# A change to a kernel

A Trainium2 kernel in Tile for eight cores. Each change is traced through the code before it is run; then its result is given, and at the end why.

## The inputs

From the reference program:

~~~python
kernel_name = 'mk_sandwich_d1_jaxref_r4_9863d5'
~~~

The reference program's inputs, by name, type and shape, before any split over the cores:

~~~text
L0_attn_hidden_states: bfloat16 [2, 2048, 1024]
L0_attn_w_qkv: bfloat16 [1536, 1024]
L0_attn_b_qkv: bfloat16 [1536]
L0_attn_w_dense: bfloat16 [1024, 1024]
L0_attn_b_dense: bfloat16 [1024]
L0_ffn_W_base: bfloat16 [1024, 1024]
L0_ffn_b_base: bfloat16 [1024]
L0_ffn_W_router: bfloat16 [8, 1024]
L0_ffn_A: bfloat16 [8, 16, 1024]
L0_ffn_B: bfloat16 [8, 1024, 16]
~~~

## The kernel

This version passes the check below. Parts that the changes do not touch are left out, as marked.

~~~python
import functools
import itertools
import numpy as np
import ml_dtypes
from concourse import mybir
import concourse.bass as bass
from concourse.masks import make_identity
ACT = mybir.ActivationFunctionType
ALU = mybir.AluOpType
F32 = mybir.dt.float32
BF = mybir.dt.bfloat16
ALL8 = ("core_a", "core_b", "hbm")
EPS = 1e-5
SM_SCALE = 1.0 / 32.0
PACE = 1.1, 0.8
WARM = 0.5
SAFE_LO, SAFE_HI = 1e-25, 1e25
def input_shard_spec():
    return {
        "L0_attn_hidden_states": ("core_a", None, None),
        "L0_attn_w_qkv": (None, ALL8),
        "L0_attn_w_dense": (None, ("core_a", "core_b")),
        "L0_ffn_W_base": (None, ALL8),
        "L0_ffn_W_router": (None, ALL8),
        "L0_ffn_A": (None, None, ALL8),
        "L0_ffn_B": (None, ALL8, None),
    }
def _rope_table():
    inv = (1.0 / 1000000.0 ** (np.arange(0, 32, 2, dtype=np.float32) / 32)).astype(np.float32)
    d = np.arange(128) % 32
    tab = np.zeros((4, 128, 2, 512), np.float32)
    for c in range(4):
        tok = ((4 * np.arange(8)[:, None] + c) * 64 + np.arange(64)[None, :]).reshape(-1).astype(np.float32)
        ang = (tok[None, :] * inv[d % 16][:, None]).astype(np.float32)
        tab[c, :, 0] = np.cos(ang)
        tab[c, :, 1] = np.where(d < 16, -1.0, 1.0)[:, None] * np.sin(ang)
    return tab.reshape(4, 128, 2, 4, 128).transpose(0, 1, 3, 2, 4).astype(ml_dtypes.bfloat16)
def _consts():
    t = np.zeros((128, 320), np.float32)
    for k in range(128):
        t[k, k] = 1.0
        t[k, 128 + (k ^ 16)] = 1.0
        t[k, 256 + k % 64 + 1 : 320] = -1e30
    return t.astype(ml_dtypes.bfloat16)
def _select():
    t = np.zeros((16, 8, 128), np.float32)
    for g in range(8):
        t[g, g] = 1.0
        t[8 + g, g] = 1.0
    return t.astype(ml_dtypes.bfloat16)
def kernel(tc, ins, outs):
    nc = tc.nc
    x_in = ins["L0_attn_hidden_states"]
    w_qkv, b_qkv = ins["L0_attn_w_qkv"], ins["L0_attn_b_qkv"]
    w_dense, b_dense = ins["L0_attn_w_dense"], ins["L0_attn_b_dense"]
    W_base, b_base = ins["L0_ffn_W_base"], ins["L0_ffn_b_base"]
    W_router, A_in, B_in = ins["L0_ffn_W_router"], ins["L0_ffn_A"], ins["L0_ffn_B"]
    out = outs[0]
    G = [list(range(8))]
    pid_sp = nc.sync.partition_id()
    pid_dv = nc.vector.partition_id()
    rope_dram = nc.inline_tensor(_rope_table(), name="rope_tab")
    const_dram = nc.inline_tensor(_consts(), name="const_tab")
    sel_dram = nc.inline_tensor(_select(), name="sel_tab")
    c_sp = nc.sync.snap(pid_sp % 4)
    c_dv = nc.vector.snap(pid_dv % 4)
    b4_sp = nc.sync.snap(pid_sp // 4 * 4)
    b4_dv = nc.vector.snap(pid_dv // 4 * 4)
    VG = nc.dram_tensor("vgather", [8, 9, 64, 264], BF)
    OB = [nc.dram_tensor("ogather%d" % t, [8, 128, 1024], BF) for t in range(4)]
    with (
        tc.tile_pool(name="const", bufs=1) as cst,
        tc.tile_pool(name="wts", bufs=1) as wts,
        tc.tile_pool(name="work", bufs=2) as wk,
        tc.tile_pool(name="pp", bufs=4) as ppool,
        tc.tile_pool(name="small", bufs=3) as sm,
        tc.tile_pool(name="psS", bufs=2, space=bass.MemoryType.PSUM) as psS,
        tc.tile_pool(name="psV", bufs=2, space=bass.MemoryType.PSUM) as psV,
        tc.tile_pool(name="psO", bufs=1, space=bass.MemoryType.PSUM) as psO,
    ):
        WKV = wts.tile([128, 8, 512], BF, name="WKV")
        WQ = wts.tile([128, 8, 1024], BF, name="WQ")
        WD = wts.tile([128, 8, 1024], BF, name="WD")
        WF = wts.tile([128, 8, 1288], BF, name="WF")
        KG = wts.tile([128, 72, 2, 64], BF, name="KG")
        KGv = KG[:].rearrange("p (r b) h k -> p r b (h k)", r=8)
        FL = wts.tile([128, 8, 16], BF, name="FL")
        shared = [WKV[:], WQ[:], WD[:], WF[:], KG[:], FL[:], VG[:]] + [o[:] for o in OB]
        with tc.collective(replica_groups=G, shared_outs=shared, sems=22) as cc:
            sems = list(cc.sems)
            def bcast(dst, src, pattern, *acq):
                s = sems.pop(0)
                inc = cc.remote_dma_broadcast_einops(dst, src, remote_sem=s, repeat=pattern)
                cc.wait_inc(s, inc, acquire=list(acq))
            warm_in = cst.tile([1, 8], F32, name="warm_in")
            ctab = cst.tile([128, 320], BF, name="ctab")
            ident, perm, cmask = ctab[:, 0:128], ctab[:, 128:256], ctab[:, 256:320]
            w_nat = wts.tile([96, 16, 128], BF, name="w_nat")
            wv = w_qkv[:, :].rearrange("(k e p) f -> p e k f", k=8, e=2)
            wnv = w_nat[:].rearrange("p (k e) f -> p e k f", e=2)
            nc.scalar.dma_start(out=wnv[:, 1], in_=wv[:, 1])
            nc.scalar.dma_start(out=ctab[:], in_=const_dram[:, :])
            nc.vector.memset(warm_in[:], 0.0)
            nc.scalar.activation(out=warm_in[:], in_=warm_in[:], func=ACT.Exp)
            xt = wts.tile([128, 4, 1024], BF, name="xt")
            xv = x_in[0].rearrange("(t jj c i) f -> c jj i t f", c=4, i=64, jj=2)
            def load_x(lo, hi):
                for jj in range(2):
                    nc.sync.dma_start(
                        out=xt[jj * 64 : jj * 64 + 64, lo:hi, :],
                        in_=xv[bass.ds(c_sp, 1), jj, :, lo:hi].rearrange("c i t f -> (c i) t f"),
                    )
            zero = cst.tile([64, 264], BF, name="zero")
            nc.gpsimd.memset(zero[:], 0.0)
# ... lines 115 to 117 left out
            brow = cst.tile([12, 128], BF, name="brow")
# ... lines 119 to 121 left out
            bv = cst.tile([1, 256], BF, name="bv")
# ... lines 123 to 126 left out
            ones1 = cst.tile([1, 128], BF, name="ones1")
            nc.gpsimd.memset(ones1[:], 1.0)
            onesb = cst.tile([128, 128], BF, name="onesb")
            nc.gpsimd.memset(onesb[:], 1.0)
            euler = cst.tile([128, 1], F32, name="euler")
            nc.gpsimd.memset(euler[:], float(np.e))
            mhalf = cst.tile([128, 1], F32, name="mhalf")
            nc.gpsimd.memset(mhalf[:], -0.5)
            iota8 = cst.tile([128, 8], F32, name="iota8")
# ... lines 136 to 138 left out
            def banks(*tags):
                turn = itertools.cycle(tags)
                def get(dt_, n):
                    tag = next(turn)
                    t_ = (psV if tag == "acc" else psO).tile([128, 512], F32, tag=tag, name="p_" + tag)
                    return t_[:].bitcast(dt_)[:, :n] if dt_ != F32 else t_[:, :n]
                get.skip = lambda: next(turn)
                return get
            bank_a, bank_b, bank_all = banks("oA"), banks("oB"), banks("oA", "oB", "acc", "acc")
            def stage(n):
                return wk.tile([128, 1288], BF, tag="stage", name="stage", bufs=3)[:, :n]
            order = tc.manual_schedule()
            order.__enter__()
            def warm(n, pool=psV, tag="acc"):
                ps = pool.tile([128, 512 if pool is psV else 1024], F32, tag=tag, name="warm")
                for _ in range(n):
                    nc.tensor.matmul(ps[:, 0:320], lhsT=ident, rhs=ctab[:], start=True, stop=True)
            ptw = [None, None]
            for e in (1, 0):
                ptw[e] = psS.tile([128, 1024], F32, tag="S", name="ptw")[:].bitcast(BF)[:, 0:1024]
# ... lines 159 to 173 left out
            rope = cst.tile([128, 4, 2, 128], BF, name="rope")
            def load_rope(lo, hi):
                nc.sync.dma_start(
                    out=rope[:, lo:hi], in_=rope_dram[bass.ds(c_sp, 1), :, lo:hi].rearrange("c p t s i -> (c p) t s i")
                )
            def behind(src_, *dsts):
                for dst in dsts:
                    nc.vector.tensor_scalar(out=dst, in0=src_, scalar1=0.0, scalar2=None, op0=ALU.mult)
# ... lines 182 to 184 left out
            biasT = cst.tile([128, 10], F32, name="biasT")
            pt = bank_a(BF, 1024)
            nc.tensor.transpose(pt[:, 0:12], brow[:], ident[0:12, 0:12])
            bsrc = pt[:, 0:12].rearrange("p (h s) -> p h s", h=2)
# ... lines 189 to 194 left out
            def rstd_of(mv):
                r = sm.tile([128, 1], F32, tag="rstd", name="rstd")
                ve = sm.tile([128, 1], F32, tag="ve", name="ve")
                nc.vector.tensor_scalar(out=ve[:], in0=mv[:, 1:2], scalar1=EPS, scalar2=None, op0=ALU.add)
                nc.gpsimd.tensor_tensor(out=r[:], in0=ve[:], in1=mhalf[:], op=ALU.pow)
                return r
            def stats():
                return sm.tile([128, 2, 6], F32, tag="st", name="st")
            def moments(st):
                mv = sm.tile([128, 2], F32, tag="mv", name="mv")
                nc.vector.bn_aggr(out=mv[:], in_=st[:].rearrange("p a b -> p (a b)"))
                return mv[:, 0:1], rstd_of(mv)
            def scaled(dst, src, mr):
                nc.vector.tensor_scalar(
                    out=dst, in0=src, scalar1=mr[0], scalar2=mr[1][:], op0=ALU.subtract, op1=ALU.mult
                )
            def half(n):
                return slice(n * 512, n * 512 + 512)
            def transposed(dst, src, pt, act=False):
                for n in range(2):
                    for k in range(4 * n, 4 * n + 4):
                        nc.tensor.transpose(pt[:, k * 128 : k * 128 + 128], src[:, k * 128 : k * 128 + 128], ident)
                    if act:
                        d = dst[:, 4 * n : 4 * n + 4].rearrange("p k c -> p (k c)")
                        if n == 0:
                            nc.scalar.copy(out=d, in_=pt[:, half(n)])
                        else:
                            nc.vector.tensor_copy(out=d, in_=pt[:, half(n)])
                if not act:
                    nc.vector.tensor_copy(out=dst.rearrange("p k c -> p (k c)"), in_=pt)
            class Rope:
                def __init__(self, dst3, ps, bias_cols, nblk, t, act):
                    self.dst3, self.ps, self.nblk, self.t = dst3, ps, nblk, t
                    self.qb = wk.tile([128, 512], BF, tag="qb", name="qb")[:, : 128 * nblk]
# ... lines 229 to 234 left out
                    else:
                        nc.vector.tensor_tensor(
                            out=self.blocks(self.qb),
                            in0=self.blocks(ps),
                            in1=bias_cols.unsqueeze(2).broadcast_to([128, nblk, 128]),
                            op=ALU.add,
                        )
                def blocks(self, a):
                    return a.rearrange("p (b t) -> p b t", b=self.nblk)
                def turn(self):
                    nblk = self.nblk
                    qs = wk.tile([128, 512], BF, tag="qs", name="qs", bufs=1)[:, : 128 * nblk]
                    nc.vector.stream_shuffle(out=qs, in_=self.qb, mask=[d ^ 16 for d in range(32)])
                    t1 = wk.tile([128, 512], BF, tag="t1", name="t1", bufs=1)[:, : 128 * nblk]
                    t2 = wk.tile([128, 512], BF, tag="t2", name="t2", bufs=1)[:, : 128 * nblk]
                    cos = rope[:, self.t, 0].unsqueeze(1).broadcast_to([128, nblk, 128])
                    sin = rope[:, self.t, 1].unsqueeze(1).broadcast_to([128, nblk, 128])
                    nc.vector.tensor_tensor(out=self.blocks(t1), in0=self.blocks(self.qb), in1=cos, op=ALU.mult)
                    nc.vector.tensor_tensor(out=self.blocks(t2), in0=self.blocks(qs), in1=sin, op=ALU.mult)
                    four = lambda a: a.rearrange("p (b j q) -> p b j q", b=nblk, j=2)
                    nc.vector.tensor_tensor(out=self.dst3, in0=four(t1), in1=four(t2), op=ALU.add)
            VGf = VG[:, :, :, :].rearrange("r b p f -> (r b) p f")
            src_dv, src_sp = [], []
# ... lines 258 to 264 left out
            row3 = nc.sync.snap((b4_sp + 3) * 9)
            sent, turned = set(), set()
            xnT, Kd, Vd = {}, {}, {}
            KX = wts.tile([128, 2, 2, 64], BF, name="KX")
            VX56 = wts.tile([128, 264], BF, name="VX56")
            VX7 = wts.tile([128, 264], BF, name="VX7")
            def norm_stats(t):
                st = stats()
                for n in range(2):
                    nc.vector.bn_stats(out=st[:, n, :], in_=xt[:, t, half(n)])
                return moments(st)
            def norm_scale(t, mr):
                xn = wk.tile([128, 1024], BF, tag="xnx", name="xnx", bufs=1)
                scaled(xn[:], xt[:, t, :], mr)
                return xn
            def norm_turn(t, xn, ps, act=False):
                xT = wts.tile([128, 8, 128], BF, name="xnT%d" % t)
                transposed(xT[:], xn[:], ps(BF, 1024), act)
                xnT[t] = xT
            def piece(t, ps, act=False):
                xT = xnT[t]
                bank = ps(F32, 512)
                for h in range(2):
                    for k in range(8):
                        nc.tensor.matmul(
                            bank[:, h * 128 : h * 128 + 128],
                            lhsT=WKV[:, k, h * 128 : h * 128 + 128],
                            rhs=xT[:, k, :],
                            start=(k == 0),
                            stop=(k == 7),
                        )
                    yield 0.53
                kown = wk.tile([128, 2, 2, 64], BF, tag="kown", name="kown")
                kdst3 = kown[:].rearrange("p j h q -> p h j q")
                if act:
                    turn = Rope(kdst3, bank[:, 0:256], biasT[:, 8:10], 2, t, act)
                vps = ps(F32, 256) if act else bank[:, 256:512]
                for k in range(8):
                    nc.tensor.matmul(vps, lhsT=xT[:, k, :], rhs=WKV[:, k, 256:512], start=(k == 0), stop=False)
                    if k == 3:
                        if act:
                            turn.turn()
                        yield 0.53
                nc.tensor.matmul(vps, lhsT=ones1[:], rhs=bv[:], start=False, stop=True)
                yield 0.6
                if not act:
                    turn = Rope(kdst3, bank[:, 0:256], biasT[:, 8:10], 2, t, act)
                kdst = KGv[:, :, 1 + 2 * t : 3 + 2 * t, :].rearrange("p r b f -> p r (b f)")
                ksend = lambda: bcast(kdst, kown[:].rearrange("p j h q -> p (j h q)"), "R p f -> S p R f", kdst)
                if act:
                    ksend()
                vown = wk.tile([128, 8, 33], BF, tag="vown", name="vown")
                nc.gpsimd.memset(vown[:, :, 32:33], 1.0)
                vsrc = vps.rearrange("p (k d) -> p k d", k=8)
                if act:
                    nc.scalar.copy(out=vown[:, :, 0:32], in_=vsrc)
                else:
                    nc.vector.tensor_copy(out=vown[:, :, 0:32], in_=vsrc)
                vdst = VG[:, 1 + 2 * t : 3 + 2 * t, :, :].rearrange("r b p f -> r (b p) f")
                if not act:
                    turn.turn()
                    ksend()
                bcast(vdst, vown[:].rearrange("p k d -> p (k d)"), "R p f -> S R p f", vdst)
                sent.add(t)
                return kown
            def gather_k(t):
                kd = wts.tile([128, 2, 2, 4, 64], BF, name="Kd%d" % t)
                for r in range(4):
                    nc.vector.tensor_copy(out=kd[:, :, :, r, :], in_=KG[:, bass.ds(src_dv[r] + 2 * t, 2)])
                for i in range(2):
                    Kd[2 * t + i] = kd[:, i]
                if t < 2:
                    nc.vector.tensor_copy(
                        out=KX[:, :, t, :],
                        in_=KG[:, bass.ds((b4_dv + 3) * 9 + 2 + 2 * t, 1)].rearrange("p b h k -> p (b h) k"),
                    )
            def gather_v(t):
                vd = wts.tile([128, 2, 2, 264], BF, name="Vd%d" % t)
# ... lines 343 to 355 left out
            bd_b = cst.tile([128, 1024], BF, name="bd_b")
            bb_b = cst.tile([128, 1024], BF, name="bb_b")
            nat = {}
            def load_tail():
                wd_nat = nat["wd_nat"] = wts.tile([128, 8, 2, 64], BF, name="wd_nat")
# ... lines 361 to 366 left out
                wb_nat = nat["wb_nat"] = wts.tile([128, 8, 128], BF, name="wb_nat")
                nc.sync.dma_start(out=wb_nat[:], in_=W_base[:, :].rearrange("(n p) d -> p n d", p=128))
                a_nat = nat["a_nat"] = wts.tile([128, 128], BF, name="a_nat")
                nc.sync.dma_start(out=a_nat[:], in_=A_in[:, :, :].rearrange("e r d -> (e r) d"))
                r_nat = nat["r_nat"] = wts.tile([8, 128], BF, name="r_nat")
                nc.sync.dma_start(out=r_nat[:], in_=W_router[:, :])
                bb_nat = nat["bb_nat"] = wts.tile([128, 8, 16], BF, name="bb_nat")
# ... lines 374 to 376 left out
            def tail_weights(ps):
                wd_nat, wb_nat, a_nat, r_nat, bb_nat = (nat[k] for k in ("wd_nat", "wb_nat", "a_nat", "r_nat", "bb_nat"))
                md = stage(1024)
                pt = ps(BF, 1024)
                for n in range(8):
                    nc.tensor.transpose(
                        pt[:, n * 128 : n * 128 + 128], wd_nat[:, n].rearrange("p k d -> p (k d)"), ident
                    )
                nc.vector.tensor_copy(out=md, in_=pt)
                yield 0.5
                bcast(WD[:], md, "R p f -> S p R f", WD[:])
                yield ("gap", 1)
                mf = stage(1288)
                pt = ps(BF, 1024)
                for n in range(8):
                    nc.tensor.transpose(pt[:, n * 128 : n * 128 + 128], wb_nat[:, n], ident)
                nc.vector.tensor_copy(out=mf[:, 0:1024], in_=pt)
                yield 0.5
                pt = ps(BF, 1024)
                nc.tensor.transpose(pt[:, 0:128], a_nat[:], ident)
                nc.tensor.transpose(pt[:, 128:136], r_nat[:], ident[0:8, 0:8])
                nc.tensor.transpose(pt[:, 136:264], bb_nat[:].rearrange("p e r -> p (e r)"), ident)
                nc.vector.tensor_copy(out=mf[:, 1024:1288], in_=pt[:, 0:264])
                yield 0.2
                bcast(WF[:], mf, "R p f -> S p R f", WF[:])
            QT = [wts.tile([128, 2, 2, 4, 64], BF, name="QT%d" % t) for t in range(4)]
            def project_half(t, h, ps, act=False):
                bank = ps(F32, 512)
                for blk in range(4):
                    c0 = (h * 4 + blk) * 128
                    for k in range(8):
                        nc.tensor.matmul(
                            bank[:, blk * 128 : blk * 128 + 128],
                            lhsT=WQ[:, k, c0 : c0 + 128],
                            rhs=xnT[t][:, k, :],
                            start=(k == 0),
                            stop=(k == 7),
                        )
                    yield 0.53
                turn = Rope(QT[t][:, :, h].rearrange("p j b q -> p b j q"), bank, biasT[:, 4 * h : 4 * h + 4], 4, t, act)
                turn.turn()
                turned.add((t, h))
            PX = [wts.tile([128, 1024], BF, name="PX%d" % u) for u in range(2)]
            REC = wts.tile([128, 16, 8], F32, name="REC")
            ctxT = {}
            def attention(slots, maxima=None):
                todo = []
                step = 0
                def flush(upto):
                    while todo and todo[0][0] <= upto:
                        todo.pop(0)[1]()
                for j in slots:
                    t, jj = j // 2, j % 2
                    if jj == 0:
                        ctxT[t] = wk.tile([128, 8, 128], BF, tag="ctxT", name="ctxT", bufs=4)
                    yield ("slot", j)
                    mrow = maxima(j) if maxima is not None else None
                    for u in range(2):
# ... lines 435 to 441 left out
                        for n, tl in enumerate(tiles):
                            if tl == "x6" and mrow is None:
                                part = (PX[u][64:128], VX56[64:128])
                            else:
# ... lines 446 to 462 left out
            def scores(j, u, tl, mrow):
                t, jj = j // 2, j % 2
                q = QT[t]
                S = psS.tile([128, 1024], F32, tag="S", name="S")
                krows = slice(0, 128)
                if mrow is None:
                    n = int(max(WARM - spent[0], 0.0) * 1950)
                    for lo in range(0, n, 512):
                        m = min(n - lo, 512)
                        nc.tensor.matmul(S[:, 0:m], lhsT=ident, rhs=WKV[:, 0, 0:m], start=True, stop=True)
                    spent[0] = max(spent[0] - WARM, 0.0)
                if mrow is not None and tl == "x" and j == 5:
                    krows = slice(0, 64)
                elif tl == "x6":
                    krows = slice(64, 128)
                last = mrow is None
                for h in range(2):
                    for bk in range(2):
# ... lines 481 to 483 left out
                        rhs = q[rows, jj, h].rearrange("p b q -> p (b q)")
                        if tl == "x" and j == 5 or tl == "x6":
                            mine = slice(64, 128) if tl == "x6" else slice(0, 64)
                            nc.tensor.matmul(o[mine], lhsT=KX[rows, h, 0, :], rhs=rhs, start=True, stop=last)
# ... lines 488 to 509 left out
                if mrow is not None:
                    nc.vector.tensor_scalar(
                        out=S[krows, :], in0=S[krows, :], scalar1=2000.0, scalar2=None, op0=ALU.min
                    )
                if tl == "x" and j == 5 and mrow is None:
                    P = PX[u]
                elif tl == (j, 0):
                    P = ppool.tile([128, 1024], BF, tag="Pd", name="Pd", bufs=2)
                else:
                    P = ppool.tile([128, 1024], BF, tag="P", name="P")
                nc.scalar.activation(out=P[krows, :], in_=S[krows, :], func=ACT.Exp, scale=SM_SCALE)
                if tl == (j, 0):
# ... lines 522 to 529 left out
                    )
                if tl == "x" and j == 5:
                    return P[0:64], VX56[0:64]
                if tl == "x6":
# ... lines 534 to 537 left out
            class Group:
                def __init__(self, j, u, count):
                    self.j, self.u, self.count, self.n = j, u, count, 0
                    self.bank = None
                def weigh(self, P, V):
                    if self.bank is None:
                        self.bank = psV.tile([128, 512], F32, tag="acc", name="acc")
                        self.acc = self.bank[:, 0:264].rearrange("p (g d) -> p g d", g=8)
                    for h in range(2):
                        for bk in range(2):
                            kv = 4 * h + 2 * self.u + bk
                            for p in range(2):
                                c0 = bk * 512 + h * 256 + p * 128
                                nc.tensor.matmul(
                                    self.acc[:, h * 4 + bk * 2 + p, :],
                                    lhsT=P[:, c0 : c0 + 128],
                                    rhs=V[:, kv * 33 : kv * 33 + 33],
                                    start=(self.n == 0 and h == 0 and bk == 0 and p == 0),
                                    stop=(self.n == self.count - 1),
                                    skip_group_check=True,
                                )
                    self.n += 1
                def normalise(self):
                    rec = REC[:, 2 * self.j + self.u, :].unsqueeze(2)
                    nc.vector.reciprocal(out=rec, in_=self.acc[:, :, 32:33])
                    self.cn = wk.tile([128, 8, 32], BF, tag="cn", name="cn")
                    nc.vector.tensor_tensor(
                        out=self.cn[:], in0=self.acc[:, :, 0:32], in1=rec.broadcast_to([128, 8, 32]), op=ALU.mult
                    )
                def transpose(self):
                    t, jj = self.j // 2, self.j % 2
                    pt = self.bank[:, 264:392].bitcast(BF)
                    cf = self.cn[:].rearrange("p g d -> p (g d)")
                    for h in range(2):
                        nc.tensor.transpose(pt[:, h * 128 : h * 128 + 128], cf[:, h * 128 : h * 128 + 128], ident)
                    dst = ctxT[t][:].rearrange("p (h u e) t -> p u h e t", h=2, u=2)[:, self.u]
                    nc.vector.tensor_copy(
                        out=dst[:, :, :, jj * 64 : jj * 64 + 64], in_=pt.rearrange("p (h e q) -> p h e q", h=2, e=2)
                    )
                    done.add((self.j, self.u))
            done, SEL, spent = set(), [None], [0.0]
            def row_maxima(j):
                t, jj = j // 2, j % 2
                out_ = []
                for u in range(2):
                    mneg = sm.tile([128, 8], F32, tag="mneg", name="mneg")
                    for bk in range(2):
                        rows = slice(32 * (2 * u + bk), 32 * (2 * u + bk) + 32)
                        for h in range(2):
                            for p in range(2):
                                g = bk * 4 + h * 2 + p
                                lq = QT[t][rows, jj, h, 2 * p : 2 * p + 2, :].rearrange("p e q -> p (e q)")
                                S = psS.tile([128, 1024], F32, tag="S", name="S")
# ... lines 591 to 600 left out
                                m2 = sm.tile([128, 2], F32, tag="m2", name="m2")
# ... lines 602 to 604 left out
                                if j >= 5:
                                    n0, vm = {5: (1, VMX[:, 0:64]), 6: (1, VMX[:, 64:128]), 7: (2, VMX[:, 128:256])}[j]
                                    o = bank_a(F32, 64 * n0)
                                    rk = KX[rows, h, 0:n0, :].rearrange("p n k -> p (n k)")
                                    nc.tensor.matmul(o, lhsT=lq, rhs=rk, start=True, stop=False)
# ... lines 610 to 615 left out
                    mhl = sm.tile([128, 16], BF, tag="mhl", name="mhl")
# ... lines 617 to 620 left out
                    mT = sm.tile([16, 128], BF, tag="mT", name="mT")
# ... lines 622 to 624 left out
            def route(hp):
                lg = sm.tile([128, 136], F32, tag="lg", name="lg", bufs=2)
                nc.vector.tensor_copy(out=lg[:], in_=hp)
                mx = sm.tile([128, 8], F32, tag="mx", name="mx")
                ix = sm.tile([128, 8], mybir.dt.uint32, tag="ix", name="ix")
                nc.vector.max_with_indices(mx[:], ix[:], lg[:, 128:136])
                df = sm.tile([128, 1], F32, tag="df", name="df")
                nc.vector.tensor_tensor(out=df[:], in0=mx[:, 1:2], in1=mx[:, 0:1], op=ALU.subtract)
                ee = sm.tile([128, 1], F32, tag="ee", name="ee")
                nc.gpsimd.tensor_tensor(out=ee[:], in0=euler[:], in1=df[:], op=ALU.pow)
                ixf = sm.tile([128, 2], F32, tag="ixf", name="ixf")
                nc.vector.tensor_copy(out=ixf[:], in_=ix[:, 0:2])
                yield ("gap", 2)
                ep = sm.tile([128, 1], F32, tag="ep", name="ep")
                nc.vector.tensor_scalar(out=ep[:], in0=ee[:], scalar1=1.0, scalar2=0.5, op0=ALU.add, op1=ALU.mult)
                ww = sm.tile([128, 2], F32, tag="ww", name="ww")
                nc.vector.reciprocal(out=ww[:, 0:1], in_=ep[:])
                nc.vector.tensor_tensor(out=ww[:, 1:2], in0=ww[:, 0:1], in1=ee[:], op=ALU.mult)
                g1 = sm.tile([128, 8], F32, tag="g1", name="g1")
                g2 = sm.tile([128, 8], F32, tag="g2", name="g2")
                for g, n in ((g1, 0), (g2, 1)):
# ... lines 646 to 648 left out
                    )
                nc.vector.tensor_tensor(out=g1[:], in0=g1[:], in1=g2[:], op=ALU.add)
                hw = sm.tile([128, 128], BF, tag="hw", name="hw", bufs=2)
                nc.vector.tensor_tensor(
# ... lines 653 to 658 left out
            def post(t, fin, ps_):
                y = wk.tile([128, 1024], BF, tag="y", name="y")
                st = stats()
                for n in range(2):
                    ps = ps_(F32, 512)
                    for k in range(8):
                        nc.tensor.matmul(ps, lhsT=ctxT[t][:, k, :], rhs=WD[:, k, half(n)], start=(k == 0), stop=(k == 7))
                        if k % 2:
                            yield 0.53
                    nc.vector.tensor_tensor(out=y[:, half(n)], in0=ps, in1=bd_b[:, half(n)], op=ALU.add)
                    nc.vector.bn_stats(out=st[:, n, :], in_=y[:, half(n)])
                    yield ("gap", n)
                mr = moments(st)
                yield ("gap", 2)
                yn = wk.tile([128, 1024], BF, tag="yn", name="yn")
                scaled(yn[:], y[:], mr)
                x1 = wk.tile([128, 1024], BF, tag="x1", name="x1")
                nc.vector.tensor_tensor(out=x1[:], in0=yn[:], in1=xt[:, t, :], op=ALU.add)
                yield ("gap", 1)
                st = stats()
                for n in range(2):
                    nc.vector.bn_stats(out=st[:, n, :], in_=x1[:, half(n)])
                mr = moments(st)
                yield ("gap", 3)
                xn = wk.tile([128, 1024], BF, tag="xn", name="xn")
                scaled(xn[:], x1[:], mr)
                yield ("gap", 2)
                xT = wk.tile([128, 8, 128], BF, tag="x1T", name="x1T")
                transposed(xT[:], xn[:], ps_(BF, 1024))
                yield 0.5
                yield ("gap", 2)
                hp = ps_(F32, 136)
                for k in range(8):
# ... lines 692 to 695 left out
                y2 = wk.tile([128, 1024], BF, tag="y", name="y")
                st = stats()
                for n in range(2):
                    ps = ps_(F32, 512)
                    for k in range(8):
                        nc.tensor.matmul(ps, lhsT=xT[:, k, :], rhs=WF[:, k, half(n)], start=(k == 0), stop=False)
                        if k % 2:
                            yield 0.53
                        if n == 0 and k == 5:
                            hw = run(gate)
                    if n == 0:
                        yield ("hold", 1)
                        pt = ps_(BF, 128)
                        nc.tensor.transpose(pt, hw[:], ident)
                        hwT = sm.tile([128, 128], BF, tag="hwT", name="hwT", bufs=2)
                        nc.vector.tensor_copy(out=hwT[:], in_=pt)
                        ps_.skip()
                        yield ("hold", 2)
                    nc.tensor.matmul(ps, lhsT=hwT[:], rhs=WF[:, 4 * n : 4 * n + 4, 1160:1288], start=False, stop=True)
                    nc.vector.tensor_tensor(out=y2[:, half(n)], in0=ps, in1=bb_b[:, half(n)], op=ALU.add)
                    nc.vector.bn_stats(out=st[:, n, :], in_=y2[:, half(n)])
                    yield 0.27
                yield ("gap", 1)
                mr = moments(st)
                yield ("gap", 2)
                yn = wk.tile([128, 1024], BF, tag="yn", name="yn")
                scaled(yn[:], y2[:], mr)
                fin.append(wk.tile([128, 1024], BF, tag="fin", name="fin", bufs=1))
                nc.vector.tensor_tensor(out=fin[0][:], in0=yn[:], in1=x1[:], op=ALU.add)
            early_dense = []
            def dense_part(u):
                for n in range(2):
                    for k in range(8):
                        if k // 2 % 2 == u:
                            nc.tensor.matmul(
                                early_dense[n], lhsT=ctxT[3][:, k, :], rhs=WD[:, k, half(n)], start=(k == 0), stop=False
                            )
                        if k % 4 == 3 - 2 * (1 - u):
                            yield 0.53
                    if u == 1:
                        nc.tensor.matmul(early_dense[n], lhsT=ones1[:], rhs=bd_b[0:1, half(n)], start=False, stop=True)
            def start_dense(ps):
                while any(th.parts for th in threads[:-1]) or not {(6, 0), (6, 1), (7, 0)} <= done:
                    yield ("gap", 1)
                early_dense.extend(ps(F32, 512) for n in range(2))
                yield from dense_part(0)
            def post_last(t, fin, between):
                ps_all = banks("acc", "acc")
                def shift_of(mr):
                    b = sm.tile([128, 1], F32, tag="shift", name="shift")
                    nc.vector.tensor_scalar(
                        out=b[:], in0=mr[0], scalar1=mr[1][:], scalar2=-1.0, op0=ALU.mult, op1=ALU.mult
                    )
                    return b
                st = stats()
                if not early_dense:
                    S = psS.tile([128, 1024], F32, tag="S", name="S")
                    early_dense.extend(S[:, half(n)] for n in range(2))
                    run(dense_part(0))
                D = early_dense
                run(dense_part(1))
                for n in range(2):
                    nc.vector.bn_stats(out=st[:, n, :], in_=D[n])
                yield 1.9
                warm(14)
                mr = moments(st)
                z = wk.tile([128, 1024], BF, tag="y", name="y")
                st = stats()
                for n in range(2):
                    nc.vector.scalar_tensor_tensor(
                        out=z[:, half(n)], in0=D[n], scalar=mr[1][:], in1=xt[:, t, half(n)], op0=ALU.mult, op1=ALU.add
                    )
                    nc.vector.bn_stats(out=st[:, n, :], in_=z[:, half(n)])
                b1 = shift_of(mr)
                mr = moments(st)
                warm(14)
                yield 1.9
                xn = wk.tile([128, 1024], BF, tag="xn", name="xn")
                for n in range(2):
                    scaled(xn[:, half(n)], z[:, half(n)], mr)
                xT = wk.tile([128, 8, 128], BF, tag="x1T", name="x1T")
                transposed(xT[:], xn[:], ps_all(BF, 1024), act=True)
                hp = ps_all(F32, 136)
                for k in range(8):
                    nc.tensor.matmul(hp, lhsT=xT[:, k, :], rhs=WF[:, k, 1024:1160], start=(k == 0), stop=(k == 7))
                S = psS.tile([128, 1024], F32, tag="S", name="S")
                for n in range(2):
                    for k in range(8):
                        nc.tensor.matmul(S[:, half(n)], lhsT=xT[:, k, :], rhs=WF[:, k, half(n)], start=(k == 0), stop=False)
                    nc.tensor.matmul(S[:, half(n)], lhsT=ones1[:], rhs=bb_b[0:1, half(n)], start=False, stop=False)
                hw = yield from route(hp)
                x1 = wk.tile([128, 1024], BF, tag="x1", name="x1")
                nc.vector.tensor_scalar(out=x1[:], in0=z[:], scalar1=b1[:], scalar2=None, op0=ALU.add)
                between()
                pt = ps_all(BF, 128)
                nc.tensor.transpose(pt, hw[:], ident)
                hwT = sm.tile([128, 128], BF, tag="hwT", name="hwT", bufs=2)
                nc.vector.tensor_copy(out=hwT[:], in_=pt)
                st = stats()
                for n in range(2):
                    nc.tensor.matmul(
                        S[:, half(n)], lhsT=hwT[:], rhs=WF[:, 4 * n : 4 * n + 4, 1160:1288], start=False, stop=True
                    )
                    nc.vector.bn_stats(out=st[:, n, :], in_=S[:, half(n)])
                mr = moments(st)
                b2 = shift_of(mr)
                yn = wk.tile([128, 1024], BF, tag="yn", name="yn")
                f = wk.tile([128, 1024], BF, tag="fin", name="fin", bufs=1)
                nc.scalar.activation(
                    out=yn[:, half(1)], in_=S[:, half(1)], func=ACT.Identity, scale=mr[1][:], bias=b2[:]
                )
                nc.vector.scalar_tensor_tensor(
                    out=yn[:, half(0)], in0=S[:, half(0)], scalar=mr[1][:], in1=x1[:, half(0)], op0=ALU.mult, op1=ALU.add
                )
                nc.vector.tensor_scalar(out=f[:, half(0)], in0=yn[:, half(0)], scalar1=b2[:], scalar2=None, op0=ALU.add)
                nc.vector.tensor_tensor(out=f[:, half(1)], in0=yn[:, half(1)], in1=x1[:, half(1)], op=ALU.add)
                fin.append(f)
            def store(t):
                for b in range(2):
                    ov = out[b].rearrange("(j c i) f -> j c i f", c=4, i=64)
                    for jj in range(2):
                        nc.sync.dma_start(
                            out=ov[2 * t + jj], in_=OB[t][4 * b : 4 * b + 4, jj * 64 : jj * 64 + 64, :]
                        )
            def finish(t, ps):
                while "weights" not in sent or not {(2 * t + jj, u) for jj in range(2) for u in range(2)} <= done:
                    yield ("gap", 1)
                yield ("gap", 1)
                fin = []
                yield from post(t, fin, ps)
                bcast(OB[t][:, :, :], fin[0][:], "R p f -> S R p f", OB[t][:, :, :], *((WQ[:],) if t == 2 else ()))
                store(t)
            def finish_last(t, between):
                fin = []
                yield from post_last(t, fin, between)
                for n in range(2):
                    bcast(WQ[:, :, half(n)], fin[0][:, half(n)], "R p f -> S p R f", WQ[:, :, half(n)])
                for n in range(2):
                    for b in range(2):
                        ov = out[b].rearrange("(j c i) f -> j c i f", c=4, i=64)
                        for jj in range(2):
                            (nc.sync if jj else nc.scalar).dma_start(
                                out=ov[2 * t + jj, :, :, half(n)].rearrange("c i f -> i c f"),
                                in_=WQ[jj * 64 : jj * 64 + 64, 4 * b : 4 * b + 4, half(n)],
                            )
            def drain(g):
                for _ in g:
                    pass
            class Thread:
                def __init__(self, *parts):
                    self.parts, self.sleep, self.hold = list(parts), 0, False
                def advance(self):
                    while self.parts:
                        try:
                            got = next(self.parts[0])
                        except StopIteration:
                            self.parts.pop(0)
                            self.hold = False
                            continue
                        if isinstance(got, tuple):
                            self.sleep = got[1]
                            self.hold = got[0] == "hold"
                            return None
                        self.hold = True
                        return got
                    self.sleep = 1 << 30
                    return None
            def gathers():
                for t in (1, 2, 3):
                    while t not in sent:
                        yield ("gap", 1)
                    gather_v(t)
                    yield ("gap", 8)
                    gather_k(t)
                    yield ("gap", 0)
            def run(g):
                while True:
                    try:
                        next(g)
                    except StopIteration as stop:
                        return stop.value
            def turned_norm(t, xn, ps):
                norm_turn(t, xn, ps)
                yield 0.5
            def rest_of_projections(ps):
                weights = tail_weights(ps)
                yield from project_half(1, 0, ps)
                yield from project_half(1, 1, ps)
                yield from turned_norm(2, xn2, ps)
                xn3 = norm_scale(3, norm_stats(3))
                yield from next_part(weights)
                yield from piece(2, ps)
                yield from turned_norm(3, xn3, ps)
                yield from project_half(2, 0, ps)
                yield from piece(3, ps)
                yield from project_half(2, 1, ps)
                yield from next_part(weights)
                yield from project_half(3, 0, ps)
                yield from project_half(3, 1, ps)
                sent.add("weights")
            def next_part(g):
                for got in g:
                    if isinstance(got, tuple):
                        return
                    yield got
            warm(12, psS, "S")
            norm_turn(0, norm_scale(0, norm_stats(0)), bank_all, True)
            warm(6, psS, "S")
            kown0 = run(piece(0, bank_all, True))
            behind(kown0[0:1, 0, 0, 0:1], xt[0:1, 2, 0:1], xt[64:65, 2, 0:1], rope[0:1, 2, 0, 0:1])
            load_x(2, 4)
            load_rope(2, 4)
            gather_v(0)
            load_tail()
            xn1 = norm_scale(1, norm_stats(1))
            warm(6, psS, "S")
            run(project_half(0, 0, bank_all, True))
            norm_turn(1, xn1, bank_all, True)
            run(project_half(0, 1, bank_all, True))
            gather_k(0)
            run(piece(1, bank_all, True))
            warm(8, psS, "S")
            xn2 = norm_scale(2, norm_stats(2))
            bank_ab = banks("oA", "oB")
            threads = [
                Thread(gathers()),
                Thread(rest_of_projections(bank_ab)),
                Thread(finish(0, bank_ab)),
                Thread(finish(1, bank_ab)),
                Thread(finish(2, bank_ab)),
                Thread(start_dense(bank_ab)),
            ]
            def advance_all(credit, steps=1):
                for th in threads:
                    th.sleep -= steps
                for th in threads:
                    if holder[0] not in (None, th) and th is not threads[0]:
                        continue
                    while credit > 0 and th.sleep <= 0:
                        cost = th.advance()
                        if th is not threads[0]:
                            holder[0] = th if th.hold else None
                        if cost is None:
                            break
                        credit -= cost
                        spent[0] = min(spent[0] + cost, 2 * WARM)
                return credit
            credit, holder = 0.0, [None]
            for got in attention(range(8)):
                if got is not None:
                    need = 3 if got[1] == 5 else got[1] // 2
                    while got[1] not in Kd or not {(need, 0), (need, 1)} <= turned:
                        advance_all(0.6)
                    continue
                pace = 2 * PACE["weights" in sent]
                credit = advance_all(min(credit, 0.0) + pace, 2)
            def check_range():
                rr = sm.tile([128, 2], F32, tag="rr", name="rr")
                recf = REC[:].rearrange("p n g -> p (n g)")
                nc.vector.tensor_reduce(out=rr[:, 0:1], in_=recf, axis=mybir.AxisListType.X, op=ALU.min)
                nc.vector.tensor_reduce(out=rr[:, 1:2], in_=recf, axis=mybir.AxisListType.X, op=ALU.max)
                bad = sm.tile([128, 2], BF, tag="bad", name="bad")
                nc.vector.tensor_scalar(
                    out=bad[:, 0:1], in0=rr[:, 0:1], scalar1=SAFE_LO, scalar2=0.0, op0=ALU.is_ge, op1=ALU.is_equal
                )
                nc.vector.tensor_scalar(
                    out=bad[:, 1:2], in0=rr[:, 1:2], scalar1=SAFE_HI, scalar2=0.0, op0=ALU.is_le, op1=ALU.is_equal
                )
                fps = bank_a(F32, 2)
                nc.tensor.matmul(fps, lhsT=onesb[:], rhs=bad[:], start=True, stop=True)
                fl = sm.tile([128, 16], BF, tag="fl", name="fl")
                nc.gpsimd.memset(fl[:], 0.0)
                nc.vector.tensor_copy(out=fl[:, 0:2], in_=fps)
                bcast(FL[:], fl[:], "R p f -> S p R f", FL[:])
            def read_flag():
                fsum = sm.tile([128, 1], F32, tag="fsum", name="fsum")
                nc.vector.tensor_reduce(
                    out=fsum[:], in_=FL[:].rearrange("p r f -> p (r f)"), axis=mybir.AxisListType.X, op=ALU.add
                )
                flag = sm.tile([128, 1], mybir.dt.int32, tag="flag", name="flag")
                nc.vector.tensor_copy(out=flag[:], in_=fsum[:])
                return flag
            last = finish_last(3, check_range)
            if not early_dense:
                threads[-1].parts.clear()
            else:
                while threads[-1].parts:
                    threads[-1].advance()
            rest = True
            while last is not None or rest:
                if last is not None:
                    try:
                        next(last)
                    except StopIteration:
                        last = None
                rest = any(th.parts for th in threads[:-1])
                for _ in range(3 * rest):
                    advance_all(0.6)
            flag = read_flag()
            order.__exit__(None, None, None)
            unsafe = nc.values_load(flag[0:1, 0:1], min_val=0, max_val=4096)
            with tc.If(unsafe > 0):
                SEL[0] = stage(1024)[0:16, :].rearrange("p (g m) -> p g m", g=8)
                nc.sync.dma_start(out=SEL[0], in_=sel_dram[:, :, :])
                VMa, VMb = stage(1024)[0:1, :], stage(1288)[0:1, :]
                VM = [(VMa, VMb)[i // 4][:, (i % 4) * 256 : (i % 4) * 256 + 256] for i in range(8)]
                VMX = VMb[:, 1024:1280]
                for i in range(8):
                    pt = bank_a(BF, 256)
                    for a in range(2):
                        nc.tensor.transpose(pt[0:1, a * 128 : a * 128 + 128], Vd[i][:, a, 32:33], ident)
                    nc.vector.tensor_scalar(
                        out=VM[i], in0=pt[0:1, :], scalar1=-1.0, scalar2=1e30, op0=ALU.add, op1=ALU.mult
                    )
                pt = bank_a(BF, 256)
                for n, vx in enumerate((VX56, VX7)):
                    nc.tensor.transpose(pt[0:1, n * 128 : n * 128 + 128], vx[:, 32:33], ident)
                nc.vector.tensor_scalar(
                    out=VMX, in0=pt[0:1, :], scalar1=-1.0, scalar2=1e30, op0=ALU.add, op1=ALU.mult
                )
                again, total = sems.pop(0), 0
                for t in range(4):
                    drain(attention((2 * t, 2 * t + 1), row_maxima))
                    fin = []
                    drain(post(t, fin, bank_ab))
                    total += cc.remote_dma_broadcast_einops(
                        OB[t][:, :, :], fin[0][:], remote_sem=again, repeat="R p f -> S R p f"
                    )
                cc.wait_inc(again, total, acquire=[o[:] for o in OB])
                for t in range(4):
                    store(t)
~~~

## The check

Each version is built for the chip and then run in the instruction-level simulator with its race detector on. The run must end, and the outputs must be finite and agree with the reference within bounds. A version can fail by a data race, a semaphore race, a deadlock, NaN or inf, wrong values, a read of memory that it has not written, or a refusal by the build. The simulator fills memory that was never written with NaN and refuses most reads of bytes that still belong to an earlier tile. Tile gives a tile its slot at its first write; tiles of one tag take their slots in the order in which the code first writes them, while other ready work may be reordered; a deadlock over slots is found when the kernel is built.

## Change 1, to the kernel above

~~~diff
--- before.py
+++ after.py
@@ -12,8 +12,8 @@
 ALL8 = ("core_a", "core_b", "hbm")
 EPS = 1e-5
 SM_SCALE = 1.0 / 32.0
-PACE = 1.1, 0.8
-WARM = 0.5
+PACE = 0.48
+WARM = 0.3
 SAFE_LO, SAFE_HI = 1e-25, 1e25
 def input_shard_spec():
     return {
@@ -800,7 +800,7 @@
                 mr = moments(st)
                 b2 = shift_of(mr)
                 yn = wk.tile([128, 1024], BF, tag="yn", name="yn")
-                f = wk.tile([128, 1024], BF, tag="fin", name="fin", bufs=1)
+                f = wk.tile([128, 1024], BF, tag="xnx", name="xnx", bufs=1)
                 nc.scalar.activation(
                     out=yn[:, half(1)], in_=S[:, half(1)], func=ACT.Identity, scale=mr[1][:], bias=b2[:]
                 )
@@ -828,6 +828,8 @@
             def finish_last(t, between):
                 fin = []
                 yield from post_last(t, fin, between)
+                while any(th.parts for th in threads[:-1]):
+                    yield 0.0
                 for n in range(2):
                     bcast(WQ[:, :, half(n)], fin[0][:, half(n)], "R p f -> S p R f", WQ[:, :, half(n)])
                 for n in range(2):
@@ -877,7 +879,7 @@
             def turned_norm(t, xn, ps):
                 norm_turn(t, xn, ps)
                 yield 0.5
-            def rest_of_projections(ps):
+            def projections(ps):
                 weights = tail_weights(ps)
                 yield from project_half(1, 0, ps)
                 yield from project_half(1, 1, ps)
@@ -885,14 +887,17 @@
                 xn3 = norm_scale(3, norm_stats(3))
                 yield from next_part(weights)
                 yield from piece(2, ps)
+                yield from project_half(2, 0, ps)
                 yield from turned_norm(3, xn3, ps)
-                yield from project_half(2, 0, ps)
+                yield from next_part(weights)
+                sent.add("weights")
+                yield from project_half(2, 1, ps)
+            def more_projections(ps):
                 yield from piece(3, ps)
-                yield from project_half(2, 1, ps)
-                yield from next_part(weights)
-                yield from project_half(3, 0, ps)
-                yield from project_half(3, 1, ps)
-                sent.add("weights")
+                yield ("gap", 0)
+                for h in range(2):
+                    yield from project_half(3, h, ps)
+                    yield ("gap", 0)
             def next_part(g):
                 for got in g:
                     if isinstance(got, tuple):
@@ -919,8 +924,9 @@
             bank_ab = banks("oA", "oB")
             threads = [
                 Thread(gathers()),
-                Thread(rest_of_projections(bank_ab)),
+                Thread(projections(bank_ab)),
                 Thread(finish(0, bank_ab)),
+                Thread(more_projections(bank_ab)),
                 Thread(finish(1, bank_ab)),
                 Thread(finish(2, bank_ab)),
                 Thread(start_dense(bank_ab)),
@@ -931,7 +937,7 @@
                 for th in threads:
                     if holder[0] not in (None, th) and th is not threads[0]:
                         continue
-                    while credit > 0 and th.sleep <= 0:
+                    while credit > 0.25 and th.sleep <= 0:
                         cost = th.advance()
                         if th is not threads[0]:
                             holder[0] = th if th.hold else None
@@ -947,8 +953,7 @@
                     while got[1] not in Kd or not {(need, 0), (need, 1)} <= turned:
                         advance_all(0.6)
                     continue
-                pace = 2 * PACE["weights" in sent]
-                credit = advance_all(min(credit, 0.0) + pace, 2)
+                credit = advance_all(min(credit, 0.53) + 2 * PACE, 2)
             def check_range():
                 rr = sm.tile([128, 2], F32, tag="rr", name="rr")
                 recf = REC[:].rearrange("p n g -> p (n g)")
@@ -961,7 +966,7 @@
                 nc.vector.tensor_scalar(
                     out=bad[:, 1:2], in0=rr[:, 1:2], scalar1=SAFE_HI, scalar2=0.0, op0=ALU.is_le, op1=ALU.is_equal
                 )
-                fps = bank_a(F32, 2)
+                fps = banks("acc")(F32, 2)
                 nc.tensor.matmul(fps, lhsT=onesb[:], rhs=bad[:], start=True, stop=True)
                 fl = sm.tile([128, 16], BF, tag="fl", name="fl")
                 nc.gpsimd.memset(fl[:], 0.0)
~~~

### Trace

1. Hunks in order.
 - `PACE = 0.48`, `WARM = 0.3`: scheduling credit, and the filler matmul width in `scores`.
 - `f` moves from tag `fin` to tag `xnx` (both bufs=1, [128,1024] BF).
 - `finish_last` yields 0.0 while any of `threads[:-1]` has parts, before the two WQ broadcasts.
 - `rest_of_projections` splits into `projections` and `more_projections`. `project_half(2,0)` and the second `next_part(weights)` move up, and `sent.add("weights")` comes earlier.
 - The thread list gains an entry after `finish(0, bank_ab)`.
 - `credit > 0` becomes `credit > 0.25`; the carry becomes `min(credit, 0.53) + 2 * PACE`.
 - `fps` moves from bank `oA` to a psV `acc` bank.

2. Constants. The printed indexing `PACE["weights" in sent]` is removed, so a scalar is legal. With `spent[0]` = 0, `n = int(0.3 * 1950)` = 585. The loop gives m = 512, then 73, both inside `S[:, 0:m]` and within one 2 KiB bank. The scores that follow open with `start=True` in the printed matmul. The filler only shrinks from 975.

3. Can `more_projections` reach `xnT[3]` before it exists? `piece(3)` reads `xnT[t]`, set in `norm_turn(3)`.
 - `projections` is threads[1], ahead of it. Everything it yields is a number: `project_half`, `piece`, `turned_norm` yield floats, and `next_part` turns the tuple `("gap", 1)` into a return.
 - Each float sets `self.hold = True`, so `holder[0]` is this thread and `if holder[0] not in (None, th)` skips all the others except gathers.
 - On a first call with too little credit after gathers, no later thread passes `credit > 0.25` either.
 - At exhaustion `self.hold = False` and advance returns None, so the holder clears. By then `xnT[3]`, QT2 and "weights" exist.

4. Does the `weights` generator survive its split? Returning from the `for` in `next_part` does not close it, because `weights` still names it. The first part runs to the gap after the WD broadcast; the second runs to its end, including `bcast(WF[:], mf, ...)`. Only then is "weights" added, so `finish(0)` cannot trace a read of WD or WF before the `wait_inc` that acquires them.

5. `xnx`, one slot. First writes in order: xn0, xn1, xn2, xn3, then f. xn3 is written after `turned_norm(2)` has traced the transposes of xn2. Its own transposes come after `piece(2)` and `project_half(2,0)`, neither of which writes `xnx`. f follows at the end of `post_last`. Slot 5 demands `{(3,0),(3,1)} <= turned`, so xn3 has been read by then.

6. Why the tag matters: f stays live through the new wait, until the broadcasts. Had it stayed in `fin`, a pending `finish(2)` would first-write its own `fin` behind an f whose readers come later. In `xnx`, no remaining thread writes that tag. The other `post_last` tiles (z, yn, x1, S) have had their last reads traced before the wait.

7. Does the wait end? In the outer loop `next(last)` returns 0.0, `rest` is true, and three `advance_all(0.6)` run. 0.6 exceeds 0.25, so one 0.53 step is possible, and each call takes one off every sleep. A finished thread clears the holder. `start_dense` is threads[-1], outside the condition; before banks are taken it yields only gaps, so it cannot keep the holder when its parts are cleared. Once `rest` is false, `last` still gets its `next`.

8. WQ as remote destination. A peer may write WQ only after this core's `project_half(3,1)`. `finish(2)` needs `done` for slot 5, slot 5 needs (3,0) and (3,1) turned, and its OB[2] wait acquires `WQ[:]`. The new loop places both WQ broadcasts after that wait. The order is thus tighter than before.

9. Semaphores: the number of `bcast` calls is unchanged. The WF broadcast now precedes K and V of t=3. `sems.pop(0)` runs once per call, in the same order on every core, as the Python order does not depend on the core. `sems=22` therefore still suffices.

10. Does the slot-5 loop terminate? It needs `5 in Kd` and (3,0), (3,1). `gathers` does t=2 after `sent` holds 2. `more_projections` can be delayed by `finish(0)`, which either ends or releases the holder at a gap. The `("gap", 0)` yields set sleep 0 and release the holder; the next call resumes.

11. Banks oA and oB with `finish(0)` interleaved among `more_projections`. `piece(3)` with act false takes one bank; `project_half` takes one; both consume it before their gap. In `post`, the open `ps` is guarded by numeric yields, and `pt` by `("hold", 1)` and `("hold", 2)`, so the `skip` parity stays private to it. Gaps follow the reads of `ps`. The few lines after `hp` are left out; no guess is made about them.

12. `fps` in `acc`. psV has two slots. In `post_last`: xT's `pt`, then `hp`, then `fps`, then the `hw` transpose. `pt` was copied out, and `hp` is copied to `lg` at the start of `route`, so both earlier tiles are finished when their slots recur. The matmul has `start=True`, and VectorE reads a [128,2] fp32 result. PSUM collisions, which the Trainium skill's PSUM page says raise an error for two engines on one bank and quadrant, are serialised by Tile's dependency tracking here. The old `oA` could have met a bank held by a thread.

13. Work tags if finishes run late: could `y` or `x1` (bufs=2) be held by finish(1) and finish(2) while `post_last` wants a third? By cost, projections take about 12.9, more_projections 6.4, each finish about 9.7. If attention yields roughly 72 times at 0.96, supply is about 69. The yield rule itself is left out. finish(1) would fit in or near slot 5 and finish(2) in slots 6 and 7, so at most one finish should overlap `post_last`: two live tiles, which fits.

14. `start_dense` waits for all earlier threads, including the new one, and then takes oA and oB with nobody else using them. D is read before `between()`.

15. Forecast: no fault found. The riskiest new access is f in `xnx` held across the wait; it is closed by slot 5's `turned` condition and by the absence of later `norm_scale` calls. The residual risk is slot pressure between late finishes and `post_last`, which hidden lines of `attention` govern. The expectation is a pass.

Verdict before the run: it passes the check (chance of passing: 85 in 100).

### Result

The version passed the check.

## Why change 1 passed

A near version deadlocked:

~~~text
concourse.bass_interp.DeadlockException: Deadlock detected!
Tile fin_3376 (needed by I-3377, InstTensorTensor from kernel.py::724) is waiting for a slot of tag 'fin' (without tag= or offset=, a tile's tag is its name) of pool 'work' (bufs=1); all of that tag's slots are held by fin_3309.
If the tiles on a line above must be live at the same time, raise bufs= for their tag or give some of them another tag.
Core 0, ins I-3378, InstRemoteDMABroadcastHostgenTriggerAnt from kernel.py::93 deadlocked waiting for instruction I-3377, InstTensorTensor from kernel.py::724 to complete in instruction I-3378
[cut]
~~~

From that version to this one:

~~~diff
--- before.py
+++ after.py
@@ -801,5 +801,5 @@
                 b2 = shift_of(mr)
                 yn = wk.tile([128, 1024], BF, tag="yn", name="yn")
-                f = wk.tile([128, 1024], BF, tag="fin", name="fin", bufs=1)
+                f = wk.tile([128, 1024], BF, tag="xnx", name="xnx", bufs=1)
                 nc.scalar.activation(
                     out=yn[:, half(1)], in_=S[:, half(1)], func=ACT.Identity, scale=mr[1][:], bias=b2[:]
~~~

The place most likely to break is `f`. `finish_last` now holds it across `while any(th.parts for th in threads[:-1])`, and its readers, the two WQ broadcasts, are traced only after that loop. Between that loop's yields `advance_all` may run `post`, which first-writes its own result with `tag="fin"`, `bufs=1`.

In the near version `f` also had `tag="fin"`. The message has `fin_3376`, needed by `I-3377`, a tensor_tensor, waiting for the only slot, held by `fin_3309`; `I-3378`, a broadcast, waits on `I-3377`. The hunk above puts `f` at line 803; counted back from there, line 724 is `post`'s `nc.vector.tensor_tensor(out=fin[0][:], ...)`, so that is `I-3377`. `fin_3309` is then `f`, since the one line that differs changes only the tag of `f` and the deadlock is gone. The message does not say which finish thread was running that `post`. `f` could free its slot only after broadcasts that the code places behind that thread's.

With `tag="xnx"` the cycle is gone. The other writers of that tag are the `norm_scale` calls. Slot 5 waits for `{(3, 0), (3, 1)} <= turned`, so xn3 was consumed long before `f`, and no later `norm_scale` exists. The rule comes from the message and the check's text: where the code's order is kept on each engine, as here under `tc.manual_schedule()`, a one-slot tag cannot serve a second tile while the first has a reader that the code places, on its engine, behind work that waits for that second tile.

The original kernel also used `fin`, but it broadcast `f` directly after `post_last`, with no wait between. The near cycle was found at build, so nothing of it reached a chip.

The trace in hindsight. The forecast was right. Step 6 decided it: it named the `fin` cycle that the near version then showed, and the reason `xnx` avoids it. Step 5 supplied the other half, that xn3 is consumed first. Step 13 rested on guesses: the 72 attention yields come from left-out code, and the printed yields of `post` sum to 9.52, so "about 9.7" needs an unseen line. The pass settles its doubt over `y` and `x1` slots for this build, and step 9's semaphore supply. The near message shows that a finish was indeed still pending when `f` was written.

To carry over. When a change under `tc.manual_schedule()` inserts a wait for other threads between a tile's write and its last read, check whether those threads still have a first write to the same one-slot tag; if so, raise `bufs=` for the tag or give the tile a tag that nothing writes during the wait.
